# A change to a kernel

A Trainium2 kernel in Tile for eight cores. Each change is traced through the code before it is run; then its result is given, and at the end why.

## The inputs

From the reference program:

~~~python
kernel_name = 'mk_seq_postln_d2_jaxref_r8_4e1522'
~~~

The reference program's inputs, by name, type and shape, before any split over the cores:

~~~text
L0_attn_x: bfloat16 [8, 256, 128]
L0_attn_W_qkv: bfloat16 [384, 128]
L0_attn_b_qkv: bfloat16 [384]
L0_attn_W_out: bfloat16 [128, 128]
L0_attn_b_out: bfloat16 [128]
L0_ffn_gate_W: bfloat16 [128, 8]
L0_ffn_gate_b: bfloat16 [8]
L0_ffn_W1: bfloat16 [8, 128, 256]
L0_ffn_b1: bfloat16 [8, 256]
L0_ffn_W2: bfloat16 [8, 256, 128]
L0_ffn_b2: bfloat16 [8, 128]
L0_ffn_ln_gamma: bfloat16 [128]
L0_ffn_ln_beta: bfloat16 [128]
L1_attn_wg_w: bfloat16 [128, 128]
L1_attn_wg_b: bfloat16 [128]
L1_attn_wq_w: bfloat16 [128, 128]
L1_attn_wq_b: bfloat16 [128]
L1_attn_wk_w: bfloat16 [128, 128]
L1_attn_wk_b: bfloat16 [128]
L1_attn_wv_w: bfloat16 [128, 128]
L1_attn_wv_b: bfloat16 [128]
L1_attn_out_w: bfloat16 [128, 128]
L1_attn_out_b: bfloat16 [128]
L1_ffn_gate_w: bfloat16 [128, 8]
L1_ffn_w1: bfloat16 [8, 128, 256]
L1_ffn_b1: bfloat16 [8, 256]
L1_ffn_w2: bfloat16 [8, 256, 128]
L1_ffn_b2: bfloat16 [8, 128]
L1_ffn_ln_g: bfloat16 [8, 128]
L1_ffn_ln_b: bfloat16 [8, 128]
~~~

## The kernel

This version passes the check below.

~~~python
import numpy as np
import ml_dtypes
from concourse import mybir
F = mybir.dt.float32
B = mybir.dt.bfloat16
U32 = mybir.dt.uint32
A = mybir.ActivationFunctionType
O = mybir.AluOpType
BIG = 1e30
NF0 = 5
ORDER = "000" + "1" + "0101" + "0000" + "1" + "0" + "1" + "0" + "1" + "11" + "1" + "1" + "000" + "1" + "0" + "111" + "00" + "1" + "11" + "1" + "00101" + "1"
ORDER2 = "0" + "01" + "00" + "01" + "1111" + "01" + "00" + "1" + "0" + "1" + "1"
ORDER3 = "0011" + "01"
SC = float(1.0 / np.sqrt(8.0))
ORDER = "000" + "1" + "0101" + "0000" + "1" + "0" + "1" + "0" + "1" + "11" + "1" + "1" + "000" + "1" + "0" + "111" + "00" + "1" + "11" + "1" + "00101" + "1"
FILL = {(0, 0, "a"): 1, (0, 0, "o"): 1, (0, 0, "t"): 2, (0, 0, "g"): 1, (0, 1, "t"): 1, (0, 1, "w"): 2, (1, 0, "x"): 4, (1, 0, "kv"): 1, (1, 0, "a"): 2, (1, 0, "t"): 3}
def input_shard_spec():
    return {"L0_attn_x": (("core_a", "core_b", "hbm"), None, None)}
def kernel(tc, ins, outs):
    nc = tc.nc
    out = outs[0]
    ins = {k: v.ap() if hasattr(v, "ap") else v[:] for k, v in ins.items()}
    bf = ml_dtypes.bfloat16
    hh = np.arange(128) // 8
    hmn = (hh[:, None] == np.arange(16)[None, :]).astype(np.float32)
    hm_d = nc.inline_tensor(hmn, name="hm_d")
    blk_d = nc.inline_tensor(np.concatenate([hh[:, None] == hh[None, :], hmn], 1).astype(np.float32).astype(bf), name="blk_d")
    sel = np.zeros((128, 512), np.float32)
    for e in range(8):
        sel[32 * (e // 2) + e, (e % 2) * 256:(e % 2 + 1) * 256] = -BIG
    sel_d = nc.inline_tensor(sel.astype(bf), name="sel_d")
    on8 = np.zeros((128, 640), np.float32)
    on8[8::32, 0:128] = 1.0
    for j in range(4):
        on8[32 * j + 8, 128 + 128 * j:256 + 128 * j] = 1.0
    on8_d = nc.inline_tensor(on8.astype(bf), name="on8_d")
    def nosync(later, earlier, why):
        tc.add_manual_dep(later.ins, earlier.ins.name, mybir.DependencyInfo(mybir.DependencyClass.NoSync, mybir.DependencyReason.DATA), reason=why)
    with (
        tc.sbuf_pool(name="w", bufs=1) as wp,
        tc.sbuf_pool(name="k", bufs=2) as kp,
        tc.psum_pool(name="pb", bufs=2) as pb,
    ):
        def bank(a, dt=F):
            return pb.tile([128, 512] if dt == F else [128, 1024], dt, name=f"c{a}")
        wraw = wp.tile([128, 4, 128], B, name="wraw")
        nc.sync.dma_start(out=wraw[:, 0:3, :], in_=ins["L0_attn_W_qkv"].rearrange("(s p) d -> p s d", p=128))
        xb = wp.tile([128, 2, 128], B, name="xb")
        nc.scalar.dma_start(out=xb[:], in_=ins["L0_attn_x"][0].rearrange("(p a) d -> p a d", a=2))
        nc.scalar.preload_act_table_set("natural_log_exp_and_others")
        junk = wp.tile([128, 512], B, name="junk")
        nc.vector.memset(junk[:], 0.0)
        BQ = wp.tile([128, 384], B, name="BQ")
        nc.vector.memset(BQ[:].bitcast(U32), 0)
        nc.sync.dma_start(out=BQ[0:1, :], in_=ins["L0_attn_b_qkv"].rearrange("(o n) -> o n", o=1))
        hmf = wp.tile([128, 16], F, name="hmf")
        nc.sync.dma_start(out=hmf[:], in_=hm_d[:, :])
        idt = wp.tile([128, 128], B, name="idt")
        nc.gpsimd.memset(idt[:], 1.0)
        nc.gpsimd.affine_select(idt[:], idt[:], [[-1, 128]], O.is_equal, 0.0, base=0, channel_multiplier=1)
        ident = idt[:]
        onest = wp.tile([128, 256], B, name="onest")
        nc.vector.memset(onest[:], 0.0)
        nc.vector.memset(onest[0:1, :], 1.0)
        ones = onest[:]
        ones8t = wp.tile([128, 640], B, name="ones8t")
        BR = wp.tile([128, 800], B, name="BR")
        nc.vector.memset(BR[:].bitcast(U32), 0)
        nc.sync.dma_start(out=wraw[:, 3, :], in_=ins["L0_attn_W_out"])
        blkt = wp.tile([128, 144], B, name="blkt")
        blk144 = blkt[:]
        ones8 = ones8t[:, 0:128]
        def fill(t, n=1, w=512):
            dst = t[:] if t.dtype == F else t[:].bitcast(F)
            for _ in range(n):
                nc.tensor.matmul(dst[:, 0:w], junk[:, 0:128], junk[:, 0:w], start=True, stop=True, skip_group_check=True)
        rows = {}
        off = 0
        def row(key, n):
            nonlocal off
            nc.sync.dma_start(out=BR[0:1, off:off + n], in_=ins[key].rearrange("(o n) -> o n", o=1))
            rows[key] = (off, n)
            off += n
        row("L0_attn_b_out", 128)
        row("L0_ffn_gate_b", 8)
        gw = wp.tile([128, 2, 8], B, name="gw")
        nc.sync.dma_start(out=gw[:, 0, :], in_=ins["L0_ffn_gate_W"])
        nc.sync.dma_start(out=gw[:, 1, :], in_=ins["L1_ffn_gate_w"])
        gwf = wp.tile([128, 2, 8], F, name="gwf")
        nc.gpsimd.tensor_copy(gwf[:], gw[:])
        identf = wp.tile([128, 128], F, name="identf")
        nc.gpsimd.tensor_copy(identf[:], ident)
        vaug = wp.tile([128, 2, 16, 9], B, name="vaug")
        nc.gpsimd.memset(vaug[:, :, :, 8:9], 1.0)
        def ffn_weights(W1, b1, W2, b2, tag, last):
            S = wp.tile([128, 512], B, name="S" + tag)
            Bt = wp.tile([128, 128], B, name="Bt" + tag)
            nc.gpsimd.memset(Bt[:].bitcast(U32), 0)
            w1 = wp.tile([128, 8, 256], B, name="w1" + tag)
            w2 = wp.tile([128, 16, 128], B, name="w2" + tag)
            if last:
                nc.gpsimd.memset(S[:].bitcast(U32), 0)
            else:
                nc.sync.dma_start(out=S[:], in_=sel_d[:, :])
            nc.sync.dma_start(out=S[8::32, :], in_=ins[b1].rearrange("(j e) h -> j (e h)", e=2))
            nc.sync.dma_start(out=Bt[16:24, :], in_=ins[b2])
            nc.sync.dma_start(out=w1[:], in_=ins[W1].rearrange("e d h -> d e h"))
            nc.sync.dma_start(out=w2[:], in_=ins[W2].rearrange("e (s p) d -> p (e s) d", p=128))
            return w1, w2, S, Bt
        w1a, w2a, Sa, Bta = ffn_weights("L0_ffn_W1", "L0_ffn_b1", "L0_ffn_W2", "L0_ffn_b2", "a", False)
        gam = wp.tile([128, 2, 128], B, name="gam")
        nc.sync.dma_start(out=gam[:, 0, :], in_=ins["L0_ffn_ln_gamma"].partition_broadcast(128))
        nc.sync.dma_start(out=gam[:, 1, :], in_=ins["L0_ffn_ln_beta"].partition_broadcast(128))
        nc.sync.dma_start(out=blkt[:], in_=blk_d[:, :])
        nc.sync.dma_start(out=ones8t[:], in_=on8_d[:, :])
        row("L1_attn_wk_b", 128)
        row("L1_attn_wv_b", 128)
        row("L1_attn_wq_b", 128)
        row("L1_attn_wg_b", 128)
        row("L1_attn_out_b", 128)
        wl = wp.tile([128, 5, 128], B, name="wl")
        for i, n in enumerate(["wk", "wv", "wq", "wg", "out"]):
            nc.sync.dma_start(out=wl[:, i, :], in_=ins["L1_attn_%s_w" % n])
        w1b, w2b, Sb, Btb = ffn_weights("L1_ffn_w1", "L1_ffn_b1", "L1_ffn_w2", "L1_ffn_b2", "b", True)
        LG = wp.tile([128, 2, 128], B, name="LG")
        nc.gpsimd.memset(LG[:].bitcast(U32), 0)
        nc.sync.dma_start(out=LG[16:24, 0, :], in_=ins["L1_ffn_ln_g"])
        nc.sync.dma_start(out=LG[16:24, 1, :], in_=ins["L1_ffn_ln_b"])
        def brow(key, lo=0, n=None):
            o, m = rows[key]
            return BR[:, o + lo:o + lo + (n or m - lo)]
        epsc = wp.tile([128, 2], F, name="epsc")
        nc.gpsimd.memset(epsc[:, 0:1], 1e-5)
        nc.gpsimd.memset(epsc[:, 1:2], 1e-6)
        mk = [[wp.tile([128, 2, 128], B, name=f"mk{l}{a}") for a in range(2)] for l in range(2)]
        for l in range(2):
            for a in range(2):
                nc.gpsimd.memset(mk[l][a][:].bitcast(U32), 0)
                nc.gpsimd.memset(mk[l][a][:, :, 8::32], 1.0)
        allones = wp.tile([128, 128], B, name="allones")
        nc.gpsimd.memset(allones[:], 1.0)
        vv = [wp.tile([128, 144], B, name=f"vv{a}") for a in range(2)]
        for a in range(2):
            nc.gpsimd.memset(vv[a][:, 128:144], 1.0)
        xT = wp.tile([128, 256], B, name="xT")
        pw = bank(1, B)
        px = bank(0, B)
        fill(pw, NF0)
        for s in range(2):
            nc.tensor.transpose(pw[:, s * 128:(s + 1) * 128], wraw[:, s, :], ident)
        for a in range(2):
            nc.tensor.transpose(px[:, a * 128:(a + 1) * 128], xb[:, a, :], ident)
        wT = wp.tile([128, 4, 128], B, name="wT")
        nc.scalar.copy(wT[:, 0:2, :].rearrange("p s d -> p (s d)"), pw[:, 0:256])
        nc.vector.tensor_copy(xT[:], px[:, 0:256])
        pt = bank(1, B)
        for s in range(2, 4):
            nc.tensor.transpose(pt[:, (s - 2) * 128:(s - 1) * 128], wraw[:, s, :], ident)
        qk = wp.tile([128, 512], B, name="qk")
        qT = qk[:, 0:256]
        kT = qk[:, 256:512]
        qm = [wp.tile([128, 16, 128], B, name=f"qm{a}") for a in range(2)]
        def project():
            pq = [None, None]
            for s in (1, 0):
                pq[s] = bank(s)
                nc.tensor.matmul(pq[s][:, 0:256], wT[:, s, :], xT[:], start=True, stop=False)
                nc.tensor.matmul(pq[s][:, 0:256], BQ[:, s * 128:(s + 1) * 128], ones, start=False, stop=True)
            nc.vector.tensor_copy(kT, pq[1][:, 0:256])
            nc.scalar.copy(qT, pq[0][:, 0:256])
        project()
        nc.vector.tensor_copy(wT[:, 2:4, :].rearrange("p s d -> p (s d)"), pt[:, 0:256])
        def qmask(a, hs):
            for h in hs:
                nc.vector.tensor_scalar(qm[a][:, h, :], qT[:, a * 128:(a + 1) * 128], hmf[:, h:h + 1], None, O.mult)
        PT = [{}, {}]
        def scores(pa, a, hs):
            sc = pa.tile([128, 2, 512], F, name="sc")
            n = len(hs) // 2
            for i, h in enumerate(hs):
                for kt in range(2):
                    c = ((i % 2) * 2 + kt) * 128
                    nc.tensor.matmul(sc[:, i // 2, c:c + 128], kT[:, kt * 128:(kt + 1) * 128], qm[a][:, h, :],
                                     start=True, stop=True, skip_group_check=True)
            p = kp.tile([128, n, 512], B, name=f"PT{n}", bufs=8)
            nc.scalar.activation(p[:], sc[:, 0:n, :], A.Exp, scale=SC)
            for i, h in enumerate(hs):
                PT[a][h] = (p, i // 2, i % 2)
        with tc.psum_pool(name="pa", bufs=2) as pa:
            for a in range(2):
                groups = [[0, 1], [2, 3], [4, 5, 6, 7], [8, 9, 10, 11], [12, 13, 14, 15]] if a == 0 else [list(range(g, g + 4)) for g in range(0, 16, 4)]
                for gi, hs in enumerate(groups):
                    qmask(a, hs)
                    scores(pa, a, hs)
                    if a == 0 and gi == 1:
                        pv = bank(0)
                        for b in range(2):
                            sl = pv[:, b * 128:(b + 1) * 128]
                            nc.tensor.matmul(sl, xT[:, b * 128:(b + 1) * 128], wT[:, 2, :], start=True, stop=False)
                            nc.tensor.matmul(sl, ones[:, 0:128], BQ[:, 256:384], start=False, stop=True)
                        for b in range(2):
                            nc.vector.tensor_copy(vaug[:, b, :, 0:8], pv[:, b * 128:(b + 1) * 128].rearrange("p (h d) -> p h d", d=8))
        with tc.psum_pool(name="pc", bufs=1) as pc:
            def quad(j):
                return pc.tile([128, 512], F, name=f"b{j}")
            def rstd(var, name, n=1, eps=0):
                lt = kp.tile([128, n], F, name=name + "l")
                i0 = nc.scalar.activation(lt[:], var, A.Ln, bias=epsc[:, eps:eps + 1])
                r = kp.tile([128, n], F, name=name + "r")
                i1 = nc.scalar.activation(r[:], lt[:], A.Exp, scale=-0.5)
                last_lnexp.append(i0)
                last_lnexp.append(i1)
                return r
            last_lnexp = []
            def lnstats(src, name):
                st = kp.tile([128, 6], F, name=name + "st")
                nc.vector.bn_stats(st[:], src)
                ag = kp.tile([128, 2], F, name=name + "ag")
                nc.vector.bn_aggr(ag[:], st[:])
                return ag
            x1, x2, x3 = {}, {}, {}
            def fast_pv(a):
                po = bank(a)
                for h in range(16):
                    p, b, jj = PT[a][h]
                    for kt in range(2):
                        c = (jj * 2 + kt) * 128
                        nc.tensor.matmul(po[:, h * 9:h * 9 + 9], p[:, b, c:c + 128], vaug[:, kt, h, :],
                                         start=(kt == 0), stop=(kt == 1), skip_group_check=True)
                return po
            def safe_pv(a):
                po = bank(a)
                for h in range(16):
                    sc = quad(h % 4)
                    nc.tensor.matmul(sc[:, 0:256], qm[a][:, h, :], kT, start=True, stop=True)
                    mx = kp.tile([128, 1], F, name="mx")
                    nc.vector.tensor_reduce(mx[:], sc[:, 0:256], mybir.AxisListType.X, O.max)
                    nm = kp.tile([128, 1], F, name="nm")
                    nc.vector.tensor_scalar(nm[:], mx[:], -SC, None, O.mult)
                    ph = kp.tile([128, 256], B, name="phs")
                    last_lnexp.append(nc.scalar.activation(ph[:], sc[:, 0:256], A.Exp, scale=SC, bias=nm[:]))
                    pt = bank(1 - a, B)
                    for kt in range(2):
                        nc.tensor.transpose(pt[:, kt * 128:(kt + 1) * 128], ph[:, kt * 128:(kt + 1) * 128], ident)
                    pth = kp.tile([128, 256], B, name="pths")
                    nc.vector.tensor_copy(pth[:], pt[:, 0:256])
                    for kt in range(2):
                        nc.tensor.matmul(po[:, h * 9:h * 9 + 9], pth[:, kt * 128:(kt + 1) * 128], vaug[:, kt, h, :],
                                         start=(kt == 0), stop=(kt == 1), skip_group_check=True)
                return po
            okt = wp.tile([128, 2, 16], B, name="okt")
            def l0_tail(a, safe):
                po = safe_pv(a) if safe else fast_pv(a)
                pov = po[:, 0:144].rearrange("p (h n) -> p h n", n=9)
                rc = kp.tile([128, 16, 1], F, name="rc")
                nc.vector.reciprocal(rc[:], pov[:, :, 8:9])
                at = kp.tile([128, 16, 8], B, name="at")
                nc.vector.tensor_tensor(at[:], pov[:, :, 0:8], rc[:].to_broadcast([128, 16, 8]), O.mult)
                if not safe:
                    lo = kp.tile([128, 16, 1], F, name="lo")
                    nc.vector.tensor_scalar(lo[:], rc[:], 1e-30, None, O.is_ge)
                    nc.vector.scalar_tensor_tensor(okt[:, a, :].rearrange("p (h o) -> p h o", o=1), rc[:], 1e25, lo[:], O.is_le, O.mult)
                yield
                pt = bank(a, B)
                fill(pt, FILL.get((0, a, "a"), 0))
                nc.tensor.transpose(pt[:, 0:128], at[:].rearrange("p h d -> p (h d)"), ident)
                aT = kp.tile([128, 128], B, name="aT")
                nc.vector.tensor_copy(aT[:], pt[:, 0:128])
                yield
                pr = bank(a)
                fill(pr, FILL.get((0, a, "o"), 0))
                nc.tensor.matmul(pr[:, 0:128], xT[:, a * 128:(a + 1) * 128], ident, start=True, stop=False)
                nc.tensor.matmul(pr[:, 0:128], ones[:, 0:128], brow("L0_attn_b_out"), start=False, stop=False)
                nc.tensor.matmul(pr[:, 0:128], aT[:], wT[:, 3, :], start=False, stop=True)
                ag = lnstats(pr[:, 0:128], "n1")
                r = rstd(ag[:, 1:2], "n1")
                x1t = kp.tile([128, 128], F, name="x1")
                nc.vector.tensor_scalar(x1t[:], pr[:, 0:128], ag[:, 0:1], r[:], O.subtract, O.mult)
                x1[a] = x1t
                yield
            def gating(l, a, xt, name, bias):
                ps = bank(a)
                fill(ps, FILL.get((l, a, "t"), 0))
                nc.tensor.transpose(ps[:, 0:128], xt[:], identf[:])
                tf = kp.tile([128, 128], F, name=name + "Tf")
                tb = kp.tile([128, 128], B, name=name + "Tb")
                if l == 0:
                    if a == 0:
                        nc.vector.tensor_copy(tf[:], ps[:, 0:128])
                    else:
                        nc.scalar.copy(tf[:], ps[:, 0:128])
                    nc.scalar.copy(tb[:], tf[:])
                    yield
                else:
                    nc.vector.tensor_copy(tb[:], ps[:, 0:128])
                    nc.vector.tensor_copy(tf[:], ps[:, 0:128])
                    yield tb
                pg = bank(a)
                fill(pg, FILL.get((l, a, "g"), 0))
                if bias is not None:
                    nc.tensor.matmul(pg[:, 0:8], ones[:, 0:128], bias, start=True, stop=False)
                nc.tensor.matmul(pg[:, 0:8], tf[:], gwf[:, l, :], start=bias is None, stop=True)
                v8 = kp.tile([128, 8], F, name=f"v8{l}")
                nc.vector.max(v8[:], pg[:, 0:8])
                m = mk[l][a]
                if l == 0:
                    nc.vector.tensor_tensor(m[:].rearrange("p s (j c) -> p s j c", j=4)[:, :, :, 0:8],
                                            pg[:, 0:8].rearrange("p (o q e) -> p o q e", o=1, q=1).to_broadcast([128, 2, 4, 8]),
                                            v8[:, 0:2].rearrange("p (s o q) -> p s o q", o=1, q=1).to_broadcast([128, 2, 4, 8]), O.not_equal)
                nc.vector.tensor_tensor(m[:, :, 16:24], pg[:, 0:8].rearrange("p (o e) -> p o e", o=1).to_broadcast([128, 2, 8]),
                                        v8[:, 0:2].rearrange("p (s o) -> p s o", o=1).to_broadcast([128, 2, 8]), O.is_equal)
                lg = kp.tile([128, 8], F, name=f"lg{l}")
                if l == 0:
                    nc.vector.tensor_copy(lg[:], pg[:, 0:8])
                yield (tf, tb, v8, lg)
            def mask_T(l, a):
                pt = bank(a, B)
                MT = kp.tile([128, 2, 128], B, name=f"MT{l}")
                for r in range(2):
                    nc.tensor.transpose(pt[:, r * 128:(r + 1) * 128], mk[l][a][:, r, :], ident)
                if l == 0:
                    for r in range(2):
                        nc.vector.tensor_copy(MT[:, r, :], pt[:, r * 128:(r + 1) * 128])
                else:
                    nc.vector.tensor_copy(MT[:].rearrange("p r t -> p (r t)"), pt[:, 0:256])
                return MT
            class Hidden:
                def __init__(self, w1, S, mask_first, gelu):
                    self.w1, self.S, self.mf, self.gelu = w1, S, mask_first, gelu
                    self.ph = [None] * 4
                    self.h = [None] * 4
                def get(self, j):
                    if self.ph[j] is None:
                        self.ph[j] = quad(j)
                        self.h[j] = kp.tile([128, 4, 128], B, name=f"h{j}")
                    return self.ph[j]
                def mask(self, mrhs):
                    for u in range(4):
                        for j in range(4):
                            r = slice(32 * j, 32 * j + 32)
                            nc.tensor.matmul(self.get(j)[:, u * 128:(u + 1) * 128], self.S[r, u * 128:(u + 1) * 128], mrhs[r, :],
                                             start=self.mf and u == 0, stop=not self.mf and u == 3, skip_group_check=True)
                    if not self.mf:
                        for j in range(4):
                            self.evict(j)
                def bias_bank(self, j):
                    for u in range(4):
                        nc.tensor.matmul(self.get(j)[:, u * 128:(u + 1) * 128], self.S[:, u * 128:(u + 1) * 128], ones8t[:, 128 + 128 * j:256 + 128 * j],
                                         start=u == 0, stop=False, skip_group_check=True)
                def first(self, js, xTb):
                    for j in js:
                        p = self.get(j)
                        for u in range(4):
                            U = j * 4 + u
                            nc.tensor.matmul(p[:, u * 128:(u + 1) * 128], self.w1[:, U // 2, (U % 2) * 128:(U % 2 + 1) * 128], xTb,
                                             start=not self.mf and u == 0, stop=self.mf and u == 3, skip_group_check=True)
                        if self.mf:
                            self.evict(j)
                def evict(self, j):
                    h = self.h[j][:].rearrange("p u t -> p (u t)")
                    if self.gelu:
                        gelus.append(nc.scalar.activation(h, self.ph[j][:], A.Gelu))
                    elif j % 2 == 0:
                        nc.vector.tensor_scalar(h, self.ph[j][:], 0.0, None, O.max)
                    else:
                        nc.scalar.activation(h, self.ph[j][:], A.Relu)
                def unit(self, U):
                    return self.h[U // 4][:, U % 4, :]
            gelus = []
            def l0_ffn(a):
                x1t = x1[a]
                res = None
                for res in gating(0, a, x1t, "x1", brow("L0_ffn_gate_b")):
                    yield
                tf, tb, v8, lg = res
                H = Hidden(w1a, Sa, False, False)
                H.first((0, 1), tb[:])
                yield
                if a == 1:
                    H.first((2, 3), tb[:])
                    yield
                MT = mask_T(0, a)
                yield
                if a == 0:
                    H.first((2, 3), tb[:])
                    yield
                H.mask(MT[:, 0, :])
                xb1 = kp.tile([128, 128], F, name="xb1")
                nc.gpsimd.tensor_tensor(xb1[:], x1t[:], gam[:, 1, :], O.add)
                yield
                pe = bank(a)
                fill(pe, FILL.get((0, a, "w"), 0))
                for U in range(16):
                    nc.tensor.matmul(pe[:, 0:128], w2a[:, U, :], H.unit(U), start=(U == 0), stop=(U == 15))
                    if U == 7:
                        nc.tensor.matmul(pe[:, 0:128], Bta[:], MT[:, 0, :], start=False, stop=False)
                        yield
                bo = kp.tile([128, 128], B, name="bo")
                nc.vector.scalar_tensor_tensor(bo[:], pe[:, 0:128], 0.5, tf[:], O.mult, O.add)
                e1T = kp.tile([128, 128], B, name="e1T")
                late = nc.scalar.copy(e1T[:], pe[:, 0:128])
                yield
                H = Hidden(w1a, Sa, True, False)
                H.mask(MT[:, 1, :])
                yield
                for c in range(2):
                    H.first((2 * c, 2 * c + 1), bo[:])
                    yield
                nv = kp.tile([128, 1], F, name="nv")
                nc.vector.tensor_scalar(nv[:], v8[:, 0:1], -1.0, None, O.mult)
                ex = kp.tile([128, 8], F, name="ex")
                sm = kp.tile([128, 1], F, name="sm")
                last_lnexp.append(nc.scalar.activation(ex[:], lg[:], A.Exp, bias=nv[:], accum_out=sm[:]))
                nosync(last_lnexp[-1], late, "not urgent")
                wt = kp.tile([128, 2], F, name="wt")
                nc.vector.reciprocal(wt[:, 0:1], sm[:])
                e2 = kp.tile([128, 1], F, name="e2")
                last_lnexp.append(nc.scalar.activation(e2[:], v8[:, 1:2], A.Exp, bias=nv[:]))
                nosync(last_lnexp[-1], late, "not urgent")
                nc.vector.tensor_tensor(wt[:, 1:2], e2[:], wt[:, 0:1], O.mult)
                pt = bank(a, B)
                nc.tensor.transpose(pt[:, 0:128], e1T[:], ident)
                r1 = kp.tile([128, 128], F, name="r1")
                nc.vector.scalar_tensor_tensor(r1[:], pt[:, 0:128], wt[:, 0:1], x1t[:], O.mult, O.add)
                yield
                pe = bank(a)
                for U in range(16):
                    nc.tensor.matmul(pe[:, 0:128], H.unit(U), w2a[:, U, :], start=(U == 0), stop=(U == 15))
                    if U == 7:
                        nc.tensor.matmul(pe[:, 0:128], MT[:, 1, :], Bta[:], start=False, stop=False)
                        yield
                rr = kp.tile([128, 128], F, name="rr")
                nc.vector.scalar_tensor_tensor(rr[:], pe[:, 0:128], wt[:, 1:2], r1[:], O.mult, O.add)
                ag = lnstats(rr[:], "n2")
                r = rstd(ag[:, 1:2], "n2")
                u = kp.tile([128, 128], F, name="u2")
                nc.vector.scalar_tensor_tensor(u[:], rr[:], ag[:, 0:1], gam[:, 0, :], O.subtract, O.mult)
                y = kp.tile([128, 128], F, name="y2")
                nc.vector.scalar_tensor_tensor(y[:], u[:], r[:], xb1[:], O.mult, O.add)
                ag = lnstats(y[:], "n3")
                r = rstd(ag[:, 1:2], "n3")
                x2t = kp.tile([128, 128], F, name="x2")
                nc.vector.tensor_scalar(x2t[:], y[:], ag[:, 0:1], r[:], O.subtract, O.mult)
                x2[a] = x2t
                yield
            x2T, qf, kvs, sg = {}, {}, {}, {}
            def l1_proj(a):
                ps = bank(a)
                fill(ps, FILL.get((1, a, "x"), 0))
                nc.tensor.transpose(ps[:, 0:128], x2[a][:], identf[:])
                tb = kp.tile([128, 128], B, name="x2Tb")
                nc.vector.tensor_copy(tb[:], ps[:, 0:128])
                yield
                pk = bank(a)
                pv = quad(a)
                nc.tensor.matmul(pk[:, 0:128], tb[:], wl[:, 0, :], start=True, stop=False)
                nc.tensor.matmul(pk[:, 0:128], ones[:, 0:128], brow("L1_attn_wk_b"), start=False, stop=True)
                nc.tensor.matmul(pv[:, 0:128], tb[:], wl[:, 1, :], start=True, stop=False)
                nc.tensor.matmul(pv[:, 0:128], ones[:, 0:128], brow("L1_attn_wv_b"), start=False, stop=True)
                ek = kp.tile([128, 128], F, name="ek")
                rk = kp.tile([128, 128], F, name="rk")
                kf = kp.tile([128, 128], B, name="kf")
                last_lnexp.append(nc.scalar.activation(ek[:], pk[:, 0:128], A.Exp))
                nc.scalar.activation(rk[:], pk[:, 0:128], A.Relu)
                nc.vector.tensor_copy(vv[a][:, 0:128], pv[:, 0:128])
                nc.vector.scalar_tensor_tensor(kf[:], ek[:], 1.0, rk[:], O.min, O.add)
                kvs[a] = (kf, vv[a])
                yield
                pq = [quad(2), quad(3)]
                for i, n in enumerate(["wq", "wg"]):
                    sl = pq[i][:, 0:128]
                    nc.tensor.matmul(sl, wl[:, 2 + i, :], tb[:], start=True, stop=False)
                    nc.tensor.matmul(sl, brow(f"L1_attn_{n}_b"), ones[:, 0:128], start=False, stop=True)
                eq = kp.tile([128, 128], F, name="eq")
                rq = kp.tile([128, 128], F, name="rq")
                qf[a] = kp.tile([128, 128], B, name="qf")
                last_lnexp.append(nc.scalar.activation(eq[:], pq[0][:, 0:128], A.Exp))
                nc.vector.tensor_scalar(rq[:], pq[0][:, 0:128], 0.0, None, O.max)
                nc.vector.scalar_tensor_tensor(qf[a][:], eq[:], 1.0, rq[:], O.min, O.add)
                gn = kp.tile([128, 128], F, name="gn")
                nc.vector.tensor_scalar(gn[:], pq[1][:, 0:128], -1.0, 40.0, O.mult, O.min)
                eg = kp.tile([128, 128], F, name="eg")
                last_lnexp.append(nc.scalar.activation(eg[:], gn[:], A.Exp))
                last_lnexp.append(nc.scalar.activation(eg[:], eg[:], A.Ln, bias=1.0))
                sg[a] = kp.tile([128, 128], F, name="sg")
                last_lnexp.append(nc.scalar.activation(sg[a][:], eg[:], A.Exp, scale=-1.0))
                yield
            x3hl = {}
            kvm = wp.tile([128, 144], B, name="kvm")
            def l1_kv():
                pkv = bank(1)
                fill(pkv, FILL.get((1, 0, "kv"), 0))
                for a in range(2):
                    nc.tensor.matmul(pkv[:, 0:144], kvs[a][0][:], kvs[a][1][:], start=(a == 0), stop=(a == 1))
                nc.vector.tensor_tensor(kvm[:], pkv[:, 0:144], blk144, O.mult)
            def l1_attn(a):
                pn = bank(a)
                fill(pn, FILL.get((1, a, "n"), 0))
                nc.tensor.matmul(pn[:, 0:144], qf[a][:], kvm[:], start=True, stop=True)
                dz = kp.tile([128, 16, 1], F, name="dz")
                nc.vector.tensor_scalar(dz[:].rearrange("p h o -> p (h o)"), pn[:, 128:144], 1e-6, None, O.add)
                nc.vector.reciprocal(dz[:], dz[:])
                nz = kp.tile([128, 16, 8], B, name="nz")
                nc.vector.tensor_tensor(nz[:], pn[:, 0:128].rearrange("p (h d) -> p h d", d=8), dz[:].to_broadcast([128, 16, 8]), O.mult)
                yield
                pt = bank(a, B)
                fill(pt, FILL.get((1, a, "a"), 0))
                nc.tensor.transpose(pt[:, 0:128], nz[:].rearrange("p h d -> p (h d)"), ident)
                oT = kp.tile([128, 128], B, name="oT")
                nc.vector.tensor_tensor(oT[:], pt[:, 0:128], sg[a][:], O.mult)
                yield
                pr = bank(a)
                fill(pr, FILL.get((1, a, "o"), 0))
                nc.tensor.matmul(pr[:, 0:128], identf[:], x2[a][:], start=True, stop=False)
                nc.tensor.matmul(pr[:, 0:128], ones[:, 0:128], brow("L1_attn_out_b"), start=False, stop=False)
                nc.tensor.matmul(pr[:, 0:128], oT[:], wl[:, 4, :], start=False, stop=True)
                ag = lnstats(pr[:, 0:128], "n4")
                r = rstd(ag[:, 1:2], "n4")
                x3t = kp.tile([128, 128], F, name="x3")
                nc.vector.tensor_scalar(x3t[:], pr[:, 0:128], ag[:, 0:1], r[:], O.subtract, O.mult)
                x3[a] = x3t
                xh = kp.tile([128, 128], B, name="x3h")
                xl = kp.tile([128, 128], B, name="x3l")
                nc.gpsimd.tensor_copy(xh[:], x3t[:])
                nc.gpsimd.tensor_tensor(xl[:], x3t[:], xh[:], O.subtract)
                x3hl[a] = (xh, xl)
                yield
            st3 = {}
            def l1_gate(a):
                H = Hidden(w1b, Sb, True, True)
                if a == 0:
                    H.mask(ones8)
                    yield
                g = gating(1, a, x3[a], "x3", None)
                tb = next(g)
                yield
                if a == 0:
                    for c in range(2):
                        H.first((2 * c, 2 * c + 1), tb[:])
                        yield
                tf, tb, v8, lg = next(g)
                df = kp.tile([128, 2], F, name="df")
                nc.vector.tensor_scalar(df[:, 0:1], v8[:, 1:2], v8[:, 0:1], None, O.subtract)
                gelus.append(nc.scalar.activation(df[:, 1:2], df[:, 0:1], A.Tanh, scale=0.5))
                m = mk[1][a]
                wt = kp.tile([128, 2], F, name="wt3")
                nc.vector.tensor_scalar(wt[:, 0:1], df[:, 1:2], -0.5, 0.5, O.mult, O.add)
                nc.vector.tensor_scalar(wt[:, 1:2], df[:, 1:2], 0.5, 0.5, O.mult, O.add)
                dg = [kp.tile([128, 8, 128], B, name=f"dg{s}") for s in range(2)]
                for s in range(2):
                    src = m[:, s, 16:24].rearrange("p (e o) -> p e o", o=1).to_broadcast([128, 8, 128])
                    nc.gpsimd.affine_select(dg[s][:], src, [[0, 8], [-1, 128]], O.is_equal, 0.0, base=0, channel_multiplier=1)
                yield
                if a == 1:
                    for j in range(4):
                        H.bias_bank(j)
                        H.first((j,), tb[:])
                        yield
                MT = mask_T(1, a)
                yield
                oe = []
                for c in range(2):
                    po = bank(a)
                    for e in range(4):
                        for hf in range(2):
                            nc.tensor.matmul(po[:, e * 128:(e + 1) * 128], H.unit(c * 8 + e * 2 + hf), w2b[:, c * 8 + e * 2 + hf, :],
                                             start=(hf == 0), stop=(hf == 1), skip_group_check=True)
                    ot = kp.tile([128, 4, 128], B, name=f"oe{c}")
                    if a == 0:
                        nc.vector.tensor_copy(ot[:].rearrange("p e d -> p (e d)"), po[:])
                    else:
                        nc.scalar.copy(ot[:].rearrange("p e d -> p (e d)"), po[:])
                    oe.append(ot)
                    yield
                pG = quad(2 * a)
                for s in range(2):
                    nc.tensor.matmul(pG[:, s * 256:(s + 1) * 256], MT[:, s, :], LG[:].rearrange("p k d -> p (k d)"), start=True, stop=True)
                G = kp.tile([128, 2, 2, 128], F, name="G")
                for s in range(2):
                    nc.vector.tensor_scalar(G[:, s, :, :].rearrange("p k d -> p (k d)"), pG[:, s * 256:(s + 1) * 256], wt[:, s:s + 1], None, O.mult)
                XB = kp.tile([128, 128], F, name="XB")
                nc.gpsimd.tensor_tensor(XB[:], G[:, 0, 1, :], G[:, 1, 1, :], O.add)
                nc.gpsimd.tensor_tensor(XB[:], XB[:], x3[a][:], O.add)
                yield
                st3[a] = dict(MT=MT, G=G, XB=XB, oe=oe, dg=dg)
            tail_copy = []
            fin = wp.tile([128, 2, 128], B, name="fin")
            def l1_out(a):
                d = st3[a]
                MT, G, XB, oe = d["MT"], d["G"], d["XB"], d["oe"]
                t = XB
                for s in range(2):
                    ps = bank(a)
                    for n in range(2):
                        nc.tensor.matmul(ps[:, 0:128], ident, x3hl[a][n][:], start=(n == 0), stop=False)
                    nc.tensor.matmul(ps[:, 0:128], MT[:, s, :], Btb[:], start=False, stop=False)
                    for e in range(8):
                        nc.tensor.matmul(ps[:, 0:128], d["dg"][s][:, e, :], oe[e // 4][:, e % 4, :], start=False, stop=(e == 7))
                    ag = lnstats(ps[:, 0:128], f"n5{s}")
                    r = rstd(ag[:, 1:2], f"n5{s}", 1, 1)
                    ut = kp.tile([128, 128], F, name=f"u5{s}")
                    nc.vector.scalar_tensor_tensor(ut[:], ps[:, 0:128], ag[:, 0:1], G[:, s, 0, :], O.subtract, O.mult)
                    tn = kp.tile([128, 128], F, name=f"t{s}")
                    nc.vector.scalar_tensor_tensor(tn[:], ut[:], r[:], t[:], O.mult, O.add)
                    t = tn
                    yield
                agf = lnstats(t[:], "n6")
                rf = rstd(agf[:, 1:2], "n6")
                nc.vector.tensor_scalar(fin[:, a, :], t[:], agf[:, 0:1], rf[:], O.subtract, O.mult)
                yield
            good_reg = [None]
            def check_sums():
                pf = bank(1)
                nc.tensor.matmul(pf[:, 0:32], allones[:], okt[:].rearrange("p a h -> p (a h)"), start=True, stop=True)
                cnt = wp.tile([128, 1], F, name="cnt")
                nc.vector.tensor_reduce(cnt[:], pf[:, 0:32], mybir.AxisListType.X, O.add)
                cnti = wp.tile([128, 1], mybir.dt.int32, name="cnti")
                nc.vector.tensor_copy(cnti[:], cnt[:])
                yield
                good_reg[0] = nc.values_load(cnti[0:1, 0:1], min_val=0, max_val=4096, skip_runtime_bounds_check_because="a count of 4096 zeros and ones")
                yield
            chk = check_sums()
            def chain(a, safe):
                yield from l0_tail(a, safe)
                if a == 1 and not safe:
                    next(chk)
                yield from l0_ffn(a)
                if a == 1 and not safe:
                    next(chk)
                    yield
                yield from l1_proj(a)
            def run(gens, order=""):
                done = [False] * len(gens)
                def step(k):
                    try:
                        next(gens[k])
                    except StopIteration:
                        done[k] = True
                for ch in order:
                    step(int(ch))
                while not all(done):
                    for k in range(len(gens)):
                        if not done[k]:
                            step(k)
            def lg_chain(a):
                yield from l1_attn(a)
                yield from l1_gate(a)
            def network(safe):
                del gelus[:], last_lnexp[:]
                bad = None
                if safe:
                    for a in range(2):
                        run([chain(a, True)])
                else:
                    run([chain(0, False), chain(1, False)], ORDER)
                    bad = good_reg[0]
                l1_kv()
                run([l1_attn(0), l1_attn(1)], "01" * 3)
                before = list(last_lnexp)
                pre1 = nc.scalar.preload_act_table_set("gelu_and_others")
                for i in before:
                    nosync(pre1, i, "table order")
                run([l1_gate(0), l1_gate(1)], ORDER2)
                for g in gelus:
                    nosync(g, pre1, "table order")
                pre2 = nc.scalar.preload_act_table_set("natural_log_exp_and_others")
                for g in gelus:
                    nosync(pre2, g, "table order")
                n0 = len(last_lnexp)
                run([l1_out(0), l1_out(1)], ORDER3)
                for i in last_lnexp[n0:]:
                    nosync(i, pre2, "table order")
                return bad
            with tc.manual_schedule(engines={mybir.EngineType.PE}):
                good = network(False)
            with tc.If(good < 4096, preferred_fallthrough_block=False):
                network(True)
        every = wp.tile([128, 8, 256], B, name="every")
        mine = fin[:].rearrange("p a d -> p (a d)")
        with tc.collective(replica_groups=[list(range(8))], shared_outs=[every[:]], sems=1) as cc:
            (recv,) = cc.sems
            cc.remote_dma_broadcast_einops(every[:], mine, remote_sem=recv, repeat="R p f -> S p R f")
            cc.wait_inc(recv, 16, acquire=[every[:]])
        for g, eng in ((0, nc.sync), (4, nc.scalar)):
            eng.dma_start(out=out[g:g + 4].rearrange("r (p a) d -> p r (a d)", a=2), in_=every[:, g:g + 4, :])
~~~

## The check

Each version is built for the chip and then run in the instruction-level simulator with its race detector on. The run must end, and the outputs must be finite and agree with the reference within bounds. A version can fail by a data race, a semaphore race, a deadlock, NaN or inf, wrong values, a read of memory that it has not written, or a refusal by the build. The simulator fills memory that was never written with NaN and refuses most reads of bytes that still belong to an earlier tile. Tile gives a tile its slot at its first write; tiles of one tag take their slots in the order in which the code first writes them, while other ready work may be reordered; a deadlock over slots is found when the kernel is built. The race detector takes semaphore waits and drains, with what follows from them, as order. Queue order serves between TensorE's matmuls and transposes, except in the row-tile case below; on another engine it does not order a compute instruction's write after an earlier compute instruction's read, whatever the distance. It also counts as data races, when nothing orders them, two engines on one PSUM bank and 32-partition quadrant, reads included; two matmuls from different row tiles of one tiling mode into one bank and quadrant; and two Pool instructions in which different Q7 cores both read or both write the same 16 partitions, the cores being counted from each operand's start partition. A wait on an engine's compute instruction covers its earlier compute instructions. Most reads of SBUF or PSUM bytes last written under another tensor's name are refused, padding included.

## Change 1, to the kernel above

~~~diff
--- before.py
+++ after.py
@@ -204,12 +204,8 @@
             def quad(j):
                 return pc.tile([128, 512], F, name=f"b{j}")
             def rstd(var, name, n=1, eps=0):
-                lt = kp.tile([128, n], F, name=name + "l")
-                i0 = nc.scalar.activation(lt[:], var, A.Ln, bias=epsc[:, eps:eps + 1])
                 r = kp.tile([128, n], F, name=name + "r")
-                i1 = nc.scalar.activation(r[:], lt[:], A.Exp, scale=-0.5)
-                last_lnexp.append(i0)
-                last_lnexp.append(i1)
+                nc.gpsimd.tensor_scalar(r[:], var, (1e-5, 1e-6)[eps], -0.5, O.add, O.pow)
                 return r
             last_lnexp = []
             def lnstats(src, name):
~~~

### Trace

1. The single hunk is in `rstd`. It drops tile `lt` (tag `name+"l"`), the Ln and Exp activations with `epsc` as bias, and two appends to `last_lnexp`. It adds `nc.gpsimd.tensor_scalar(r[:], var, (1e-5, 1e-6)[eps], -0.5, O.add, O.pow)`. Tile `r` keeps its tag, [128, 1] F, two slots. No PSUM tile or explicit semaphore is named.

2. Is each operand legal for Pool? Calls are `rstd(ag[:, 1:2], ...)` for n1, n2, n3, n4, n50 and n51, and `rstd(agf[:, 1:2], "n6")` for n6. Every `ag`, and `agf`, comes from `lnstats`: `ag = kp.tile([128, 2], F, ...)`, and `kp` is an sbuf_pool. `r` is also in `kp`. The PSUM reads stay in `bn_stats`, on Vector. The Trainium skill's PSUM page bars GpSimd from PSUM, and no PSUM address reaches the new line. Offset 1 of an fp32 pair is 4 bytes, a multiple of the element size. The scalars are fp32 immediates. The Trainium skill does not say whether Pool takes `pow` in a tensor_scalar; nothing printed refuses it, so a residual doubt remains.

3. Do the values agree? Old: Ln(var + eps), then Exp(-0.5 * that) = (var + eps)^-0.5. New: op0 adds eps, op1 raises to -0.5. `epsc[:, 0:1]` held 1e-5 and column 1 held 1e-6; the tuple has the same order. n5 passes `f"n5{s}", 1, 1`, so eps index 1, 1e-6; the others take index 0. Variance is at least 0, so the base is at least 1e-6 and the result at most 1000: no NaN. `n` is 1 everywhere, matching the width of `var`.

4. Who writes `ag` and who consumes `r`? Vector `bn_aggr(ag[:], st[:])` writes both columns under that name before Pool reads. Consumers are Vector: `x1t`, `y`, `x2t`, `x3t`, `tn`, `fin`, each with `r[:]` or `rf[:]` as pointer scalar. The edges Vector to Pool and Pool to Vector are RAW on tiles, which the framework tracks and guards by semaphore. For n1, a=0 takes slot 0 and a=1 slot 1; in the safe path the first trip reuses slot 0, with release depending on all accessors. For the last, n6, two trips fill two slots likewise. The moved read of `ag` is on Pool, so a later `bn_aggr` into that slot waits for Pool by the release. Closed.

5. Can Pool cores collide? Neighbours on Pool are `xb1`, `xh`, `xl`, `XB` and the `dg` affine_selects, all with operands starting at partition 0 over 128 partitions. The new line also starts at 0, so core k serves the same 16 partitions in every one. `xl` reading `xh` stays on one core's partitions as well. No two different cores touch one group.

6. Do the table-order edges survive the lost appends? `before = list(last_lnexp)` still holds the softmax Exps of l0_ffn and the Exps and Lns of l1_proj, and pre1 follows each. The n4 pair is gone from the engine altogether, so it needs no edge. `gelus` still sit between pre1 and pre2. After pre2, `last_lnexp[n0:]` is empty: n5 and n6 added nothing, the loop makes zero trips, and l1_out issues no activation. An empty loop raises no error. pre2 is then a load without a user in that path.

7. Does any code index the shortened list wrongly? `last_lnexp[-1]` in l0_ffn comes directly after its own append, twice, so it names ex and then e2. `late` is the e1T copy before both. `rstd` is defined before `last_lnexp` but no longer refers to it. Nothing else indexes it.

8. Could slots deadlock? One tag per name vanished and none was added; PE order in `network(False)` is manual and unchanged. Pool work is ordered by the scheduler as it becomes ready: at n2, rr, then ag, then r, then y, with xb1 ready earlier from x1t and gam. No Pool instruction ahead needs a result that comes after r: `xh` needs x3t, which needs n4's r, and code order agrees. Cycle not found.

9. Is `epsc` a problem? It is memset twice on Pool and never read. A written tile without a reader reads no stale bytes.

10. Weighing: the riskiest new access is Pool's read of `ag[:, 1:2]` in SBUF after Vector's `bn_aggr`, closed by the tracked tile dependency and by `ag = kp.tile([128, 2], F, name=name + "ag")` being SBUF. Arithmetic and table edges hold. The one open doubt is Pool support for pow at build. The forecast is a pass.

Verdict before the run: it passes the check (chance of passing: 84 in 100).

### Result

The version was refused by the build.

~~~text
AssertionError: tensor_scalar on nc.gpsimd: op0=add and op1=pow must each be one of bypass, add, subtract, mult, max, min, is_equal, is_gt, is_ge, is_le, is_lt, the Pool engine's TENSOR_SCALAR op set (neuron-cc: NCC_IXCG966 "Instruction engine check failed (Pool)"; a bit-vector op pair is a Vector-engine-only form there, NCC_IBIR766). not_equal and the bit-vector ops run on nc.vector.tensor_scalar; divide, pow, mod and abs_max on neither engine's tensor_scalar
~~~

## Trying a fix

The build refuses the one line the change added, `nc.gpsimd.tensor_scalar(r[:], var, (1e-5, 1e-6)[eps], -0.5, O.add, O.pow)`. The message gives op0=add and op1=pow; add is in Pool's listed set and pow is not. It adds that pow runs on neither engine's tensor_scalar, so moving the line to Vector would not help. Step 2 had left this open as a doubt. All seven statistics, n1 to n6 with n50 and n51, go through this `rstd`. A repair can supply (var + eps)^-0.5 from listed operations and keep ScalarE out of it. A seed taken from the fp32 bit pattern, refined by Newton steps of mult and add on Pool, does so in that one place. Restoring Ln and Exp would undo the change.

~~~diff
--- before.py
+++ after.py
@@ -206,5 +206,15 @@
             def rstd(var, name, n=1, eps=0):
                 r = kp.tile([128, n], F, name=name + "r")
-                nc.gpsimd.tensor_scalar(r[:], var, (1e-5, 1e-6)[eps], -0.5, O.add, O.pow)
+                ve = kp.tile([128, n], F, name=name + "ve")
+                nc.gpsimd.tensor_scalar(ve[:], var, (1e-5, 1e-6)[eps], None, O.add)
+                nt = kp.tile([128, n], F, name=name + "nt")
+                nc.gpsimd.tensor_copy(nt[:], ve[:].bitcast(mybir.dt.int32))
+                nc.gpsimd.tensor_scalar(nt[:], nt[:], -0.5, 1597463007.0, O.mult, O.add)
+                nc.gpsimd.tensor_copy(r[:].bitcast(mybir.dt.int32), nt[:])
+                for _ in range(3):
+                    nc.gpsimd.tensor_tensor(nt[:], r[:], r[:], O.mult)
+                    nc.gpsimd.tensor_tensor(nt[:], nt[:], ve[:], O.mult)
+                    nc.gpsimd.tensor_scalar(nt[:], nt[:], -0.5, 1.5, O.mult, O.add)
+                    nc.gpsimd.tensor_tensor(r[:], r[:], nt[:], O.mult)
                 return r
             last_lnexp = []
~~~

Only add and mult remain in Pool's tensor_scalar. The seed is within about 4 percent even with the bit pattern rounded to fp32, and three Newton steps bring the error down to fp32 rounding. Every operand is in SBUF and starts at partition 0. Two small tags per statistic replace `lt`, which costs little space. The main risk is a Pool copy between fp32 and int32 that does not convert numerically; the in-place updates are tracked by tile. Chance of passing: 83 in 100.

The patched version passed the check.

The run confirms that the build takes the sequence of adds, mults and copies on Pool, and that the values stay within the check's bounds; the patched version was not run on a chip. The patch cures the fault and keeps `rstd` off ScalarE. It gives up the single instruction: each call now issues 16 on Pool, one behind the other. No other printed line uses `O.pow`. The run did not test three Newton steps against fewer.

## Why change 1 failed

A Pool `tensor_scalar` is legal only if each of its two ops is in the set that the instruction takes on that engine, a rule that the build's own assertion enforces. SBUF operands and immediate scalars do not lift it. Before the change the power was taken as Ln and then Exp by two ScalarE activations, so no `tensor_scalar` had to take `pow`.

On a chip. The build refuses this version, so no program exists and nothing reaches a chip.

The trace in hindsight. Step 2 went wrong. It closed with "nothing printed refuses it", which treats the lack of a printed rule as permission; step 10 kept the point as the one open doubt but still forecast a pass. The op set itself is first printed in the message. The code did hold a warning: in the kernel before the change, the compute calls on `nc.gpsimd` are only memset, affine_select, tensor_copy and `tensor_tensor` with `O.add` or `O.subtract`. `O.pow` appears nowhere, on any engine, and the kernel has no Pool `tensor_scalar`. The new line was thus new in both instruction form and op, and deserved the largest doubt.

Step 5 leaves the Pool memsets, the copies into `gwf` and `identf` and the `idt` affine_select out of its list of neighbours, but those too start at partition 0 and cover 128 partitions, so its conclusion stands. Step 1 is loose: of the two dropped activations only the Ln had `epsc` as bias. The formula of step 3, (var + eps)^-0.5, is right, and the patched version computes it by other operations. Steps 6 and 7 on the shortened `last_lnexp` agree with the code.

To carry over. When a change moves arithmetic to a Pool `tensor_scalar`, check each of its two ops against the set that this instruction takes on Pool; legal operands and correct arithmetic do not make `pow` legal there, though the same power can be built from listed ops.
